# A change to a kernel

A Trainium2 kernel in raw Bass. Each change is traced through the code before it is run; then its result is given, and at the end why.

## The kernel

This version passes the check below. Parts that the changes do not touch are left out, as marked.

~~~python
import concourse.bass as bass
from concourse import mybir
from contextlib import ExitStack
P = 128
LANES = 16
def gps_layer(nc, N, E, x, src, dst, dst_next, base, gnn_w1, gnn_w2, gnn_par, mix_par, ffn_w, ffn_par, ffn_wr, ffn_br,
              ffn_bo, out):
    fp32, i32 = mybir.dt.float32, mybir.dt.int32
    bf16, i16, u8, f32r = mybir.dt.bfloat16, mybir.dt.int16, mybir.dt.uint8, mybir.dt.float32r
    ALU, ACT, AX = mybir.AluOpType, mybir.ActivationFunctionType, mybir.AxisListType
    D = gnn_w1.shape[3]
    FB = D // P
    L = gnn_w1.shape[0]
    X = ffn_wr.shape[2]
    HC = 32
    HEADS = D // HC
    NT = (N + P - 1) // P
    NP = NT * P
    CT = 7
    NC = NT // CT
    YP = (CT + 1) // 2
    CN = CT * P
    HN = CN // 2
    TA, TB = 4, 3
    FIRST_ROWS = [0, 2, 4, 7]
    NA, NB = TA * P, TB * P
# ... lines 27 to 29 left out
    S = NC
    ST = ET // S
    GJ = 4
# ... lines 33 to 36 left out
    UW = 512
# ... lines 38 to 44 left out
    BW, BWL = 24, 14
# ... lines 46 to 60 left out
    CA = 4
# ... lines 62 to 65 left out
    WARM = 8
    LG = ET // EJ
    REAL = (E + P - 1) // P
    EPS_LN, EPS_BN, EPS_STD, EPS_FFN = 1e-5, 1e-5, 1e-5, 1e-3
    assert NC * CT == NT and S * ST == ET and TA + TB == CT and GS % PJ == 0 and ST % PJ == 0 and AT % BJ == 0
    assert PAD < HN and HN <= 512 and N - (NT - 1) * P > 0 and UW <= 512 and HB[-1][1] == NT
    assert all((b - a) * BW <= 512 for a, b in HB) and W1G > NDG and W1G + 2 * NC - 4 >= (S - 1) * G1 + QS[1] + 2
    assert W1G + 2 * NC - 2 < N1 and HN >= P
    TG = [q * GJ for q in QS] + [GS + q * GJ for q in QD]
    assert all(b - a <= 14 and a % PJ == 0 for a, b in zip(TG, TG[1:] + [ST]))
    assert len({b - a for a, b in zip(QS, QS[1:])}) == 1 and len({b - a for a, b in zip(QD, QD[1:])}) == 1
    y_table = nc.dram_tensor("y_table", (NP, D), fp32).ap()
    adjacency = nc.dram_tensor("adjacency", (S, NC, P, CT * UW), u8).ap()
# ... lines 79 to 84 stand in the diff
    with ctx:
        def sb(name, shape, dt=fp32):
            return ctx.enter_context(nc.sbuf_tensor(name, shape, dt))
        def sem(name):
            return ctx.enter_context(nc.semaphore(name))
        X_BYTES, W_BYTES = NT * D * 4, 3 * X * FB * D * 4
        YC_BYTES, AC_BYTES, LD_BYTES = CT * 2 * D * 4, CA * UW * 4, CT * UW
        YC_AT = X_BYTES
        AC_AT = YC_AT + 2 * YC_BYTES
        LD_AT = AC_AT + (NAC - 1) * AC_BYTES
        BIG_BYTES = LD_AT + NL * LD_BYTES
        assert BIG_BYTES >= X_BYTES + W_BYTES and 2 * NT * UW <= X_BYTES
        BIG_AT = (nc.sbuf_base + 31) // 32 * 32
        BIG = sb("BIG", [P, BIG_BYTES // 4])
        def at(start, size, dt=fp32):
            assert start + size <= BIG_BYTES
            a = BIG[:, start // 4:(start + size) // 4]
            return a if dt == fp32 else a.bitcast(dt)
        def f32r_at(name, shape, address):
            return nc.alloc_sbuf_tensor_at(name, shape, f32r, offset=address)
# ... lines 105 to 110 stand in the diff
        Land = [at(LD_AT + k * LD_BYTES, LD_BYTES, u8).rearrange("p (t w) -> p t w", w=UW) for k in range(NL)]
        RB_BYTES, NRB = CT * D * 4, 3
        RB_AT = X_BYTES - NRB * RB_BYTES
        assert 2 * QUAD_BYTES + AC_BYTES <= RB_AT and NT * UW <= RB_AT and len(Ac) == NAC
        Rb = [at(RB_AT + i * RB_BYTES, RB_BYTES).rearrange("p (t f) -> p t f", f=D) for i in range(NRB)]
        Rx = at(0, RB_BYTES).rearrange("p (t f) -> p t f", f=D)
        Aclear = [at(i * NT * UW, NT * UW) for i in range(2)]
        Abuf = [at(i * NT * UW, NT * UW, u8).rearrange("p (h w) -> p h w", w=UW) for i in range(2)]
        place = [0]
        def temp(n, dt=fp32, width=4):
            start, place[0] = place[0], place[0] + n * width
            return at(start, n * width, dt)
# ... lines 123 to 128 left out
        xin = [temp(CT * D).rearrange("p (t f) -> p t f", f=D)]
# ... lines 130 to 143 left out
        Z = sb("Z", [P, FB * (NP + UW)])
        Zt = Z[:, :].rearrange("p (b n) -> p b n", b=FB)
        GS_BYTES = 2 * QUAD_BYTES
        G_AT = (nc.sbuf_base + 31) // 32 * 32
        G = sb("G", [P, (GS_BYTES + 2 * D * 4 + 3 * GJ * P * 4) // 4])
# ... lines 149 to 151 left out
        raw0 = [G[:, q * GJ * D:(q + 1) * GJ * D].rearrange("p (j f) -> p j f", j=GJ) for q in range(RQ0)]
        assert RQ0 * GJ * D * 4 <= GS_BYTES and RQ == 4
        grow = G[:, GS_BYTES // 4:GS_BYTES // 4 + 2 * D].rearrange("p (i f) -> p i f", i=2)
        onehot = f32r_at("onehot", [P, 2, GJ, P], G_AT + GS_BYTES + 2 * D * 4)
        onehotL = G[:, GS_BYTES // 4 + 2 * D + 2 * GJ * P:].rearrange("p (j n) -> p j n", j=GJ)
# ... lines 157 to 162 left out
        Tx = [rel[:, 0:HN], rest[:, 0:HN], idx[:, 0:HN].bitcast(fp32)]
        Th = [at(X_BYTES + W_BYTES + i * HN * 4, HN * 4) for i in range(3)]
        biased = [G[:, 2 * FB * CN + X * D + i * D:2 * FB * CN + X * D + (i + 1) * D] for i in range(2)]
        biased += [at(X_BYTES + W_BYTES + 3 * HN * 4, D * 4), sb("biased3", [P, D])[:, :]]
# ... lines 167 to 174 stand in the diff
        mvec = at(2 * MX_BYTES + 4 * D * 4, D * 4)
        mtot = at(2 * MX_BYTES + 5 * D * 4, D * 4).rearrange("p (b n) -> p b n", b=FB)
        msq = at(2 * QUAD_BYTES + AC_BYTES, TA * D * 4).rearrange("p (t f) -> p t f", f=D)
        assert 2 * MX_BYTES + 6 * D * 4 <= 2 * QUAD_BYTES and 2 * QUAD_BYTES + AC_BYTES + TA * D * 4 <= RB_AT
# ... lines 179 to 189 left out
        Wr = sb("Wr", [P, FB, X])
# ... lines 191 to 196 left out
        ident = sb("ident", [P, P])
# ... lines 198 to 205 left out
        lst = sb("lst", [P, CT, 6])
        lmv = sb("lmv", [P, CT, 2])
        lve = sb("lve", [P, CT])
        lsd = sb("lsd", [P, CT])
        lrs = sb("lrs", [P, CT])
        lsc, lsh = (sb(n, [P, 2, CT]) for n in ("lsc", "lsh"))
# ... lines 212 to 219 left out
        kvacc = sb("kvacc", [P, FB, P])
        mcol = sb("mcol", [P, 3, FB])
        wmx = sb("wmx", [P, 3, NT])
        wgt = sb("wgt", [P, NT, X])
        bank = [ctx.enter_context(nc.psum_tensor(f"bank{i}", [P, 512], fp32)) for i in range(8)]
        s_const, s_w1, s_w2, s_wf = (sem(f"s_{n}") for n in ("const", "w1", "w2", "wf"))
# ... lines 226 to 232 stand in the diff
        s_g0 = [sem(f"s_g0{q}") for q in range(RQ0)]
        s_g = [sem(f"s_g{q}") for q in range(RQ)]
        s_fl = [sem(f"s_fl{i}") for i in range(2)]
        s_ap = [sem(f"s_ap{k}") for k in range(NL)]
        s_stray = [sem(f"s_stray{i}") for i in range(EJ)]
        s_held = sem("s_held")
        s_pool, s_poolv, s_viol, s_prep, s_flag, s_fp, s_fpsq, s_map, s_sr, s_edge = (
            sem(f"s_{n}") for n in ("pool", "poolv", "viol", "prep", "flag", "fp", "fpsq", "map", "sr", "edge"))
        s_ln, s_lnsq, s_lsh, s_xn, s_tr, s_zx, s_zero = (
            sem(f"s_{n}") for n in ("ln", "lnsq", "lsh", "xn", "tr", "zx", "zero"))
        s_h, s_y, s_rc = (sem(f"s_{n}") for n in ("h", "y", "rc"))
        s_oh, s_gh, s_gl, s_mmq, s_ev, s_gt, s_add = (sem(f"s_{n}") for n in ("oh", "gh", "gl", "mmq", "ev", "gt", "add"))
        s_sh, s_sl, s_ac, s_dn, s_dad = (sem(f"s_{n}") for n in ("sh", "sl", "ac", "dn", "dad"))
        s_am, s_doh, s_dmm, s_aev = (sem(f"s_{n}") for n in ("am", "doh", "dmm", "aev"))
        s_lr, s_loh, s_lmm, s_lev, s_ltr, s_ladd = (sem(f"s_{n}") for n in ("lr", "loh", "lmm", "lev", "ltr", "ladd"))
        s_mone, s_mv, s_msq, s_kv, s_kvc, s_mf, s_mm = (
            sem(f"s_{n}") for n in ("mone", "mv", "msq", "kv", "kvc", "mf", "mm"))
        s_par, s_z1, s_z1e, s_bst, s_bn, s_bnsq, s_bnr, s_a1, s_z2, s_z2e = (
            sem(f"s_{n}") for n in ("par", "z1", "z1e", "bst", "bn", "bnsq", "bnr", "a1", "z2", "z2e"))
        s_h6, s_ftr, s_x2, s_logit, s_lgd, s_wv, s_wexp = (
            sem(f"s_{n}") for n in ("h6", "ftr", "x2", "logit", "lgd", "wv", "wexp"))
        s_fs = [sem(f"s_fs{i}") for i in range(2)]
        s_fx, s_ft = sem("s_fx"), sem("s_ft")
        s_fh, s_fe, s_fv, s_fo, s_fw, s_fb, s_fa = (sem(f"s_{n}") for n in ("fh", "fe", "fv", "fo", "fw", "fb", "fa"))
        block = ctx.enter_context(nc.Block())
        def hold(eng, s, value):
            eng.wait_ge(s, value)
            eng.sem_inc(s_held, 1)
        N_VIOL = 31
        N_PREP = 26
        N_LN = 2 * CT + 2
# ... lines 264 to 273 left out
        def first_layer(l):
            return isinstance(l, int) and l == 0
        def units(l):
            return DU0 if first_layer(l) else S
# ... lines 278 to 353 left out
        def dense_done(l, x_):
            if first_layer(l):
                return s_dn, x_ + 1
            if x_ < PRE:
                return s_dn, 2 * NBLK0 + (l - 1) * PRE + x_ + 1
            return s_mmq, quads_before(l) + STEP_OF[x_] + 1
# ... lines 360 to 380 left out
        def pair_tiles(m):
            return 2 if m < YP - 1 else CT - 2 * (YP - 1)
# ... lines 383 to 409 left out
        def _(sp):
            for c in range(2):
                sp.dma_start(xin[c], x_t[:, c * CT:(c + 1) * CT, :]).then_inc(s_x[c], LANES)
# ... lines 413 to 431 left out
            def load_rows(l, pos):
# ... lines 433 to 443 left out
                sp.dma_start(Rb[row_buffer(pos)], y_t[:, c * CT:(c + 1) * CT, :]).then_inc(s_rl[row_buffer(pos)], LANES)
            def load_block(l, k):
# ... lines 446 to 449 left out
                sp.dma_start(Land[k % NL].rearrange("p t w -> p (t w)"), adjacency[k % units(l), CHUNKS[k // units(l)]]
                             ).then_inc(s_ap[k % NL], LANES)
            def dense_loads(l):
                u = units(l)
# ... lines 454 to 457 left out
            def stray_indices(l):
                if first_layer(l):
                    sp.wait_ge(s_flag, 1)
                strays = sp.value_load(flag[0:1, 0:1], min_val=0, max_val=ET * P)
                with sp.If(strays):
# ... lines 463 to 471 stand in the diff
                if c + 2 < NC:
                    sp.wait_ge(s_xn, (c + 1) * CT)
                    sp.dma_start(xin[c % 2], x_t[:, (c + 2) * CT:(c + 3) * CT, :]).then_inc(s_x[c + 2], LANES)
                sp.wait_ge(s_zx, 2 * (c + 1))
                sp.dma_start(xn_cols[:, :, c * CN:(c + 1) * CN], Zt[:, :, c * CN:(c + 1) * CN]).then_inc(s_xt, LANES)
# ... lines 477 to 483 left out
            for pos in range(NRB):
                load_rows(0, pos)
            for k in range(NL - 1):
                load_block(0, k)
            sp.wait_ge(s_fl[0], (S + 1) // 2 * LANES)
# ... lines 489 to 494 stand in the diff
                    load_block(l, k)
                for c in range(NC):
# ... lines 497 to 502 stand in the diff
            with sp.Fori(L - 1, L) as l:
                layer(l)
            sp.wait_ge(s_sl, L * NC)
# ... lines 506 to 521 stand in the diff
                sp.wait_ge(s_fa, FA0 + (c + 1) * X * CT)
                sp.dma_start(out[ds(c * CN, CN), :].rearrange("(t p) f -> p t f", p=P),
                             Xrow[:, ds(c * CT, CT), :]).then_inc(s_out, LANES)
            sp.wait_ge(s_fa, FA0 + NC * X * CT)
            t0 = (NC - 1) * CT
            sp.dma_start(out[t0 * P:(NT - 1) * P, :].rearrange("(t p) f -> p t f", p=P),
                         Xrow[:, t0:NT - 1, :]).then_inc(s_out, LANES)
            sp.dma_start(out[(NT - 1) * P:N, :], Xrow[0:P - PAD, NT - 1, :]).then_inc(s_out, LANES)
            sp.wait_ge(s_out, (NC + 1) * LANES)
        @block.gpsimd
        def _(pool):
            nc.gpsimd.memset(ones[:, :], 1.0).then_inc(s_pool, 1)
            nc.gpsimd.memset(zero[:, :], 0.0).then_inc(s_pool, 1)
            nc.gpsimd.memset(ident[:, :], 0.0).then_inc(s_pool, 1)
            nc.gpsimd.memset(headmask[:, :], 1.0 / N).then_inc(s_pool, 1)
            nc.gpsimd.memset(kvacc[:, :, :], 0.0).then_inc(s_pool, 1)
            nc.gpsimd.iota(iota_i[:, :], [[1, P]], base=0, channel_multiplier=0).then_inc(s_pool, 1)
            nc.gpsimd.iota(wstart_i[:, :], [[P, NT]], base=0, channel_multiplier=0).then_inc(s_pool, 1)
            nc.gpsimd.iota(gmin_i, [[CN, S], [0, ST // PJ]], base=0, channel_multiplier=0).then_inc(s_pool, 1)
# ... lines 541 to 553 left out
            def edge_data():
# ... lines 555 to 562 left out
                nc.gpsimd.tensor_tensor(bad, dst_f, dnx_f, ALU.subtract).then_inc(s_edge, 1)
                hold(pool, s_edge, 5)
                same = dnx_f[:, 0:ET - 1]
                nc.gpsimd.tensor_tensor(same, dst_f[:, 0:ET - 1], dst_f[:, 1:ET], ALU.subtract).then_inc(s_edge, 1)
# ... lines 567 to 571 left out
                nc.gpsimd.tensor_tensor(same, same, outside[:, 0:ET - 1], ALU.mult).then_inc(s_edge, 1)
            def table_rows():
                hold(pool, s_viol, N_VIOL)
                nc.gpsimd.tensor_scalar(brow_f, idx[:, :], float(NT), None, ALU.mult).then_inc(s_map, 1)
                nc.gpsimd.tensor_scalar(dnx_f, dnx_i, float(1 - NT * P), None, ALU.mult).then_inc(s_map, 1)
# ... lines 577 to 581 left out
            def gather(l, n):
                rows, s_rows, _ = gathered(l, n)
# ... lines 584 to 627 left out
            def first_low_terms(l):
                hold(pool, s_sh, l * NC + 1)
                nc.gpsimd.tensor_tensor(Ych[0][:, 0:CA, 1, :], Rb[row_buffer(0)][:, 0:CA, :],
                                        Ych[0][:, 0:CA, 0, :].bitcast(fp32), ALU.subtract).then_inc(s_slp, 1)
# ... lines 632 to 635 left out
            def combined_weights(e, second, count):
# ... lines 637 to 639 left out
                add(s3, a(0, 0), a(1, 0), ALU.subtract).then_inc(s_fs[second], 1)
                hold(pool, s_fs[second], count + 1)
                add(s2, s1, a(0, 0), ALU.subtract).then_inc(s_fs[second], 1)
                hold(pool, s_fs[second], count + 3)
                add(s4, a(0, 1), s2, ALU.subtract).then_inc(s_fs[second], 1)
            def combined_inputs(b, t, s, count, last):
                add(t[0], b(0, 1), b(0, 0), ALU.subtract).then_inc(s, 1)
                hold(pool, s, count + 1)
                add(t[1], b(1, 1), t[0], ALU.subtract).then_inc(s, 1)
                add(b(0, 1), b(1, 1), b(0, 1), ALU.subtract).then_inc(s, 1)
                hold(pool, s, count + 2)
                last()
                add(t[2], b(1, 0), t[1], ALU.subtract).then_inc(s, 1)
# ... lines 653 to 686 left out
        def _(pe):
            mm, tr = nc.tensor.matmul, nc.tensor.transpose
            def transposes(q, rows, free):
                for k in range(CT):
                    pe.wait_ge(s_xn, q * CT + k + 1)
                    if k == 0:
                        free(0)
                    if k == TA:
                        free(1)
                    i = k if k < TA else k - TA
                    for b in range(FB):
                        last = tr(bank[(4 if k < TA else 6) + b][:, i * P:(i + 1) * P],
                                  rows[:, k, b * P:(b + 1) * P], ident[:, :])
                    if k in (TA - 1, CT - 1):
                        last.then_inc(s_tr, 1)
            def rows_of_h(l):
                for c in range(NC):
                    for m in range(YP):
# ... lines 705 to 709 left out
                        if c > 0:
                            pe.wait_ge(s_rc, ((l - 1) * NC + c - 1) * YP + m + 1)
# ... lines 712 to 717 left out
            def warm(n):
                for _ in range(n):
                    mm(bank[4][:, 0:2 * P], ones[:, :], ones[:, :].unsqueeze(1).broadcast_to([P, 2, P]), start=True, stop=True)
            def quad(l, n):
# ... lines 722 to 726 left out
                rows, s_rows, there = gathered(l, n)
# ... lines 728 to 764 left out
            def build_adjacency(B):
                u, q, i = B // BU, B % BU, B % BR
                d = pe.value_load(step_i[0:1, B:B + 1], min_val=0, max_val=BW - 1) if q else None
                for c, (h0, h1) in enumerate(HB):
                    dest = build_bank(B, c)[:, 0:(h1 - h0) * BW]
# ... lines 770 to 806 left out
            def dense_half(l, x_):
                k, h = x_ // 2, x_ % 2
                pos = k // units(l)
                if x_ == 1:
                    pe.wait_ge(s_sl, l * NC + 1)
                if h == 0:
                    if k == 0 and not first_layer(l):
                        pe.wait_ge(s_slp, l)
                    elif k % units(l) == 0:
                        pe.wait_ge(s_sl, l * NC + pos + 1)
# ... lines 817 to 826 left out
            def w1_part(l, i):
# ... lines 828 to 845 left out
                    pe.wait_ge(s_z1e, l * W1_PARTS + last + 1)
                for fo in range(FB):
                    for b in range(FB):
                        last = mm(z1_bank(h, fo)[:, 0:n1 - n0], W1[:, b, fo * P:(fo + 1) * P], Zt[:, b, n0:n1],
# ... lines 850 to 855 stand in the diff
                    dense_half(l, x_)
                for n in range(quads(l)):
                    if first_layer(l):
                        quad(l, n)
# ... lines 860 to 869 left out
                    else:
                        if w1_at(l, n) is not None:
                            w1_part(l, w1_at(l, n))
                        if n >= w1_step(W1_PARTS - 2):
                            warm(1)
                        quad(l, n)
                if not first_layer(l):
                    warm(1)
                group_columns(l, GROUP_OF[quads(l) - 1])
                if not first_layer(l):
                    warm(1)
                for i in w1_rest(l):
# ... lines 882 to 888 stand in the diff
                    for h in range(2):
                        if c > 0 and h == 0 or c == 0 and h == 1:
                            pe.wait_ge(s_a1, l * (NC + 2) + c + FB + h + (c > 0))
                        n0, n1 = half_cols(c, h)
                        if c > 0:
                            pe.wait_ge(s_z2e, l * HALVES + 2 * c + h - 1)
                        for fo in range(FB):
                            for b in range(FB):
                                if c == h == fo == 0:
                                    pe.wait_ge(s_a1, l * (NC + 2) + b + 1)
# ... lines 899 to 904 stand in the diff
                def free(a):
                    if c > 0:
                        pe.wait_ge(s_zx, 2 * (c - 1) + a + 1)
                return free
# ... lines 909 to 911 left out
            mm(bank[0][:, 0:2], ones[:, :], n_bad[:, :], start=True, stop=True).then_inc(s_viol, 1)
            transposes(NC - 1, xn2[(NC - 1) % 2], first_free(NC - 1))
            pe.wait_ge(s_zx, 2 * NC)
            pe.wait_ge(s_prep, N_PREP)
            mm(bank[0][:, 0:1], ones[:, :], n_out[:, :], start=True, stop=True).then_inc(s_prep, 1)
            pe.wait_ge(s_flag, 1)
            gather_stage(0)
            w2_stage(0)
            for l in range(1, L):
                rows_of_h(l)
                warm(WARM)
# ... lines 923 to 962 stand in the diff
                    b, t = lambda i, h: block_of(h1T, i, h), Th
                else:
                    b, t = lambda i, h: Zt[:, i, ds(c * CN + h * HN, HN)], Tx
                a = lambda i, j: We[:, second, e, j, i * P:(i + 1) * P]
# ... lines 967 to 969 left out
                for i, name in enumerate(PRODUCTS):
# ... lines 971 to 985 left out
                    mm(product_bank(e, second, name)[:, 0:HN], w, x_, start=True, stop=True).then_inc(s_fh, 1)
# ... lines 987 to 995 left out
            pe.wait_ge(s_wf, 3 * X * LANES)
            pe.wait_ge(s_lgd, NC)
# ... lines 998 to 1011 left out
        def _(act):
            af = nc.scalar.activation
            def ln_sqrt(q):
                act.wait_ge(s_ln, q * N_LN + 2 * CT + 1)
                af(lsd[:, :], lve[:, :], ACT.Sqrt).then_inc(s_lnsq, 1)
            def evict_transposed(q, c, free):
                for a, (n, off, b0) in enumerate(((NA, 0, 4), (NB, NA, 6))):
                    act.wait_ge(s_tr, q * 2 + a + 1)
                    free(a)
                    for b in range(FB):
                        last = nc.scalar.copy(Zt[:, b, c * CN + off:c * CN + off + n], bank[b0 + b][:, 0:n])
                    last.then_inc(s_zx, 1)
            def affine(c, func, s, n0=0, n1=CN, each=False):
                for b in range(FB):
                    z = Zt[:, b, c * CN + n0:c * CN + n1]
                    last = af(z, z, func, bias=bsh[:, b:b + 1], scale=bsc[:, b:b + 1])
                    if each or b == FB - 1:
                        last.then_inc(s, 1)
            def rows_of_h():
                for a, b in zip(FIRST_ROWS, FIRST_ROWS[1:]):
                    affine(0, ACT.Relu, s_h, a * P, b * P)
                for c in range(1, NC):
                    affine(c, ACT.Relu, s_h)
# ... lines 1035 to 1040 stand in the diff
                    act.wait_ge(s_rc, ((l - 1) * NC + CHUNKS[pos] + 1) * YP)
                nc.scalar.copy(Ych[pos % 2][:, :, 0, :], Rb[row_buffer(pos)]).then_inc(s_sh, 1)
            def quad_high(l, n):
                rows, s_rows, there = gathered(l, n)
                act.wait_ge(s_rows, there)
                if n >= RQ:
                    act.wait_ge(s_mmq, quads_before(l) + n - RQ + 1)
                nc.scalar.copy(Gsp[n % RQ][:, 0:tiles(n), 0, :], rows[:, 0:tiles(n), :])
                if n > 0 or not (isinstance(l, int) and l == 1):
                    act.wait_ge(s_gl, (l - 1) * N1 + n)
                for j in range(0, tiles(n), 2):
                    last = nc.scalar.copy(quad_bank(j), rows[:, j:j + 2, :])
                last.then_inc(s_gh, 1)
            def cast_half(l, x_):
# ... lines 1055 to 1058 left out
                if x_ >= NAC:
                    act.wait_ge(*dense_done(l, x_ - NAC))
# ... lines 1061 to 1072 left out
            def bn_sqrt(n):
                act.wait_ge(s_bn, n * N_BN + FB)
                af(bsd[:, :], bmv[:, :, 1], ACT.Sqrt, bias=eps_bn[:, 0:1]).then_inc(s_bnsq, 1)
# ... lines 1076 to 1100 left out
            def mixing(i):
                act.wait_ge(s_mv, i * N_MV + 5)
                m = (SETS[i][2] - SETS[i][1]) * HEADS
                af(mh[:, 2, 0:m], mh[:, 1, 0:m], ACT.Sqrt, scale=1.0 / (HC - 1)).then_inc(s_msq, 1)
# ... lines 1105 to 1158 left out
            def normalised(c):
                ln_sqrt(c)
                act.wait_ge(s_lsh, c + 1)
                if c >= 2:
                    act.wait_ge(s_tr, 2 * (c - 1))
                    act.wait_ge(s_xs[c % 2], c // 2 * LANES)
                for k in range(CT):
                    af(xn2[c % 2][:, k, :], xin[c % 2][:, k, :], ACT.Identity, bias=lsh[:, c % 2, k:k + 1],
                       scale=lsc[:, c % 2, k:k + 1]).then_inc(s_xn, 1)
                act.wait_ge(s_xn, (c + 1) * CT)
                act.dma_start(y_t[:, c * CT:(c + 1) * CT, :], xn2[c % 2]).then_inc(s_xs[c % 2], LANES)
            normalised(0)
            for c in range(NC):
# ... lines 1172 to 1174 left out
                if c == 2:
                    act.wait_ge(s_fp, 2)
                    af(fsc[:, :, :, :], fsc[:, :, :, :], ACT.Sqrt).then_inc(s_fpsq, 1)
            for b in range(FB):
                last = nc.scalar.copy(Zt[:, b, NP:NP + UW], zero[:, 0:1].broadcast_to([P, UW]))
# ... lines 1180 to 1183 left out
            w2_stage(0, True)
            for l in range(1, L):
                w2_stage(l - 1, False)
                rows_of_h()
# ... lines 1188 to 1202 stand in the diff
                dest = (h1T, h2T)[second]
                act.wait_ge(s_fh, product(n, second, "p1"))
                nc.scalar.copy(block_of(dest, 1, 1), product_bank(e, second, "p1")[:, 0:HN]).then_inc(s_fe, 1)
                for j, (name, i, h) in enumerate((("c11", 0, 0), ("c22", 1, 1), ("c12", 0, 1), ("c21", 1, 0))):
                    between(j)
                    act.wait_ge(s_fv, summed(n, second, name))
                    x_ = block_of(dest, i, h)
                    af(x_, x_, ACT.Relu, bias=fsh[:, second, e, i:i + 1], scale=fsc[:, second, e, i:i + 1]).then_inc(s_fe, 1)
            def bias_shares(c, e, k):
                act.wait_ge(s_fb, (c * X + e) * CT + k + 1 - NSH + FB0)
                nc.scalar.mul(biased[(e * CT + k) % NSH], bo_b[:, e, :], wgt[:, ds(c * CT + k, 1), e]).then_inc(s_fw, 1)
# ... lines 1214 to 1233 left out
        def _(dve):
            V = nc.vector
            tt, tsc, stt = V.tensor_tensor, V.tensor_scalar, V.scalar_tensor_tensor
# ... lines 1237 to 1239 left out
            def steps(s, start, total):
                n = [0]
                def step(ins):
                    n[0] += 1
                    assert n[0] <= total
# ... lines 1245 to 1265 stand in the diff
                    dve.wait_ge(s_yd[c % NRB], stored(l, before))
                for m in range(YP):
                    n = pair_tiles(m)
                    dve.wait_ge(s_y, ((l - 1) * NC + c) * YP + m + 1)
                    V.tensor_copy(row_place(c)[0][:, 2 * m:2 * m + n, :], bank[m][:, 0:n * D].rearrange(
                        "p (t f) -> p t f", f=D)).then_inc(s_rc, 1)
            def low_terms(l, pos):
                dve.wait_ge(s_sh, l * NC + pos + 1)
                for i in range(0 if first_layer(l) or pos > 0 else CA, CT):
                    last = tt(Ych[pos % 2][:, i, 1, :], Rb[row_buffer(pos)][:, i, :],
                              Ych[pos % 2][:, i, 0, :].bitcast(fp32), ALU.subtract)
                last.then_inc(s_sl, 1)
            def quad_low(l, n):
                dve.wait_ge(s_gh, (l - 1) * N1 + n + 1)
                for j in range(0, tiles(n), 2):
                    last = tt(Gsp[n % RQ][:, j:j + 2, 1, :], quad_bank(j), Gsp[n % RQ][:, j:j + 2, 0, :].bitcast(fp32),
                              ALU.subtract)
# ... lines 1283 to 1290 left out
            def build_one_hots(B):
# ... lines 1292 to 1295 left out
                for j in range(n):
                    t = first + j
                    tsc(srcoh[:, i, j, :], iota16[:, 0:P], slo[:, t:t + 1], None, ALU.is_equal).then_inc(s_doh, 1)
                    tsc(wide[:, i, j, :], iota16[:, :], key[:, t:t + 1], None, ALU.is_equal).then_inc(s_doh, 1)
# ... lines 1300 to 1335 left out
            def mix_matrix():
# ... lines 1337 to 1352 left out
                last.then_inc(s_mm, 1)
# ... lines 1354 to 1373 left out
            def add_dense(l, k, groups):
                u = k % units(l)
                first = dve.value_load(sb_i[0:1, u:u + 1], min_val=0, max_val=N - 1)
                dve.wait_ge(*dense_done(l, 2 * k + 1))
                if groups or not first_layer(l):
                    dve.wait_ge(s_add, groups_before(l) + groups)
                for b in range(FB):
# ... lines 1381 to 1383 left out
                    tt(win, win, bank[2 * (k % 2) + b][:, 0:UW], ALU.add).then_inc(s_dad, 1)
            def part_stats(k, n0, n1):
                for b in range(FB):
                    V.bn_stats(bst[:, b, k, :], Zt[:, b, n0:min(n1, N)]).then_inc(s_bst, 1)
            def bank_stats(k, h, n, there, value, l, second):
                parts = (W1_PARTS, HALVES)[second]
                for b in range(FB):
                    dve.wait_ge(there, value + b + 1)
                    V.bn_stats(bst[:, b, k, :], z1_bank(h, b)[:, 0:n]).then_inc(s_bst, 1)
                    hold(dve, s_bst, (l * (W1_PARTS + HALVES) + W1_PARTS + second * HALVES - 1) * FB + b + 1)
                    V.bn_aggr(bmv[:, b, :], bst[:, b, 0:parts, :].rearrange("p a s -> p (a s)")).then_inc(s_bn, 1)
# ... lines 1395 to 1401 left out
            def general_pass(l):
                strays = dve.value_load(flag[0:1, 0:1], min_val=0, max_val=ET * P)
                with dve.If(strays):
                    with dve.Fori(0, LG) as g:
                        with dve.Fori(0, NT) as w:
                            n = (l * LG + g) * NT + w
                            V.tensor_scalar(relL[:, :], rest[:, ds(g * EJ, EJ)], wstart[:, ds(w, 1)], None,
                                            ALU.subtract).then_inc(s_lr, 1)
# ... lines 1410 to 1414 left out
                            V.tensor_copy(grow[:, 0, :], bank[7][:, 0:D]).then_inc(s_lev, 1)
# ... lines 1416 to 1477 left out
            def bn_coefficients(l, second):
# ... lines 1479 to 1481 left out
                step(tt(bmu[:, :], bmv[:, :, 0], parl[:, o, :], ALU.add))
                step(tt(bmu[:, :], parl[:, o, :], bmu[:, :], ALU.subtract))
                dve.wait_ge(s_bnsq, n + 1)
                step(V.reciprocal(brs[:, :], bsd[:, :]))
                step(tt(bsc[:, :], brs[:, :], parl[:, o + 1, :], ALU.mult))
# ... lines 1487 to 1494 stand in the diff
                            dve.wait_ge(s_z2e, l * HALVES + 2 * c + h + 1)
                            part_stats(2 * c + h, *half_cols(c, h))
                        else:
                            bank_stats(2 * c + h, h, N - half_cols(c, h)[0], s_z2, (l * HALVES + 2 * c + h) * FB, l, 1)
                bn_coefficients(l, 1)
            def layer_parameters(l):
                if not first_layer(l):
                    dve.wait_ge(s_bnr, 2 * l)
                V.tensor_copy(parl[:, :, :], par[:, ds(l, 1), :, :].rearrange("p l k b -> p (l k) b")).then_inc(s_par, 1)
                hold(dve, s_par, l + 1)
# ... lines 1505 to 1525 stand in the diff
            def group_windows():
                dve.wait_ge(s_edge, 2)
                step(V.tensor_copy(gmin_f, gmin_i))
                early = sections(gmin_f)[:, :, 0:TG[1] // PJ]
                step(tsc(early, early, float(CN), 0.0, ALU.subtract, ALU.max))
                late = sections(gmin_f)[:, S - 1, TG[GPS - 1] // PJ:GS // PJ]
                step(tsc(late, late, float(LAST_PART), None, ALU.max))
                for a, b, n in ((0, GS, GPS), (GS, ST, len(QD))):
# ... lines 1534 to 1536 left out
                    step(tt(six(gb_f), firsts.unsqueeze(3).broadcast_to([P, S, n, m // PJ]), six(gmin_f), ALU.max))
                    rest_ = slice((a + n * m) // PJ, b // PJ)
                    step(tt(sections(gb_f)[:, :, rest_], sections(brow_f)[:, :, a + (n - 1) * m:a + (n - 1) * m + 1].broadcast_to(
                        [P, S, (b - a - n * m) // PJ]), sections(gmin_f)[:, :, rest_], ALU.max))
                last_ = sections(gb_f)[:, S - 1, 0:GS // PJ]
                step(tsc(last_, last_, float((NC - 1) * CN + HN - P), None, ALU.min))
# ... lines 1543 to 1575 left out
            def ffn_roots():
                for i in range(2):
                    tsc(fsc[:, i, :, :], fpar[:, 5 * i + 4, :, :], EPS_FFN, None, ALU.add).then_inc(s_fp, 1)
            def ffn_parameters():
# ... lines 1580 to 1586 left out
                for i in range(2):
                    tt(fsh[:, i, :, :], fsh[:, i, :, :], fpar[:, 5 * i + 2, :, :], ALU.add).then_inc(s_fp, 1)
# ... lines 1589 to 1636 left out
            V.tensor_copy(flag[:, :], bank[0][:, 0:1]).then_inc(s_flag, 1)
# ... lines 1638 to 1641 left out
            dve.wait_ge(s_tr, 2 * NC)
# ... lines 1643 to 1648 left out
            for l in range(1, L):
                layer_parameters(l)
                for c in range(NC):
                    copy_rows(l, c)
                gather_stage(l)
# ... lines 1654 to 1681 stand in the diff
            over = lambda a: a.unsqueeze(2).broadcast_to([P, NT, X])
            dve.wait_ge(s_lgd, NC)
            step(V.tensor_reduce(wmx[:, 0, :], wgt[:, :, :], AX.X, ALU.max))
            step(tt(wgt[:, :, :], wgt[:, :, :], over(wmx[:, 0, :]), ALU.subtract))
            dve.wait_ge(s_wexp, 1)
            step(V.tensor_reduce(wmx[:, 1, :], wgt[:, :, :], AX.X, ALU.add))
            step(V.reciprocal(wmx[:, 2, :], wmx[:, 1, :]))
            step(tt(wgt[:, :, :], wgt[:, :, :], over(wmx[:, 2, :]), ALU.mult))
            def hidden(n, e, second):
                dest = (h1T, h2T)[second]
                c11, c12, c21, c22 = (block_of(dest, i, h) for i in range(FB) for h in range(2))
                def plus(name, to, a, needs, product_):
# ... lines 1694 to 1698 left out
                    tt(to, a, product_bank(e, second, product_)[:, 0:HN], ALU.add).then_inc(s_fv, 1)
# ... lines 1700 to 1727 left out
def kernel(**inputs):
# ... lines 1729 to 1732 left out
    N, D = a["x"].shape
    E = a["src"].shape[0]
    L = a["L0_gnn_W1"].shape[0]
    X = a["L0_ffn_W1"].shape[0]
    FB = D // P
    NP = -(-N // P) * P
# ... lines 1739 to 1779 left out
~~~

## The check

Each version is built for the chip and then run in the instruction-level simulator with its race detector on. The run must end, and the outputs must be finite and agree with the reference within bounds. A version can fail by a data race, a semaphore race, a deadlock, NaN or inf, wrong values, a read of memory that it has not written, or a refusal by the build. The simulator fills memory that was never written with NaN and refuses most reads of bytes that still belong to an earlier tile. The race detector takes semaphore waits and drains, with what follows from them, as order. Queue order serves between TensorE's matmuls and transposes, except in the row-tile case below; on another engine it does not order a compute instruction's write after an earlier compute instruction's read, whatever the distance. It also counts as data races, when nothing orders them, two engines on one PSUM bank and 32-partition quadrant, reads included; two matmuls from different row tiles of one tiling mode into one bank and quadrant; and two Pool instructions in which different Q7 cores both read or both write the same 16 partitions, the cores being counted from each operand's start partition. A wait on an engine's compute instruction covers its earlier compute instructions. Most reads of SBUF or PSUM bytes last written under another tensor's name are refused, padding included.

## Change 1, to the kernel above

~~~diff
--- before.py
+++ after.py
@@ -79,6 +79,7 @@
     xn_cols = nc.dram_tensor("xn_cols", (P, FB, NP), fp32).ap()
     x_t = x.rearrange("(t p) f -> p t f", p=P)
     y_t = y_table.rearrange("(p t) f -> p t f", p=P)
+    x_mixed = nc.dram_tensor("x_mixed", (NP, D), fp32).ap().rearrange("(p t) f -> p t f", p=P)
     src_rows = nc.dram_tensor("src_rows", (P, ET), i32).ap()
     ds = bass.ds
     ctx = ExitStack()
@@ -105,6 +106,9 @@
         Xrow = at(0, X_BYTES).rearrange("p (t f) -> p t f", f=D)
         We = at(X_BYTES, W_BYTES).rearrange("p (k e b f) -> p k e b f", k=3, e=X, b=FB)
         Ych = [f32r_at(f"Ych{i}", [P, CT, 2, D], BIG_AT + YC_AT + i * YC_BYTES) for i in range(2)]
+        mixq = at(YC_AT + YC_BYTES, FB * CN * 4).rearrange("p (b n) -> p b n", b=FB)
+        xq = at(YC_AT + YC_BYTES + FB * CN * 4, CT * D * 4).rearrange("p (t f) -> p t f", f=D)
+        assert FB * CN * 4 + CT * D * 4 <= YC_BYTES
         QUAD_BYTES = GJ * 2 * D * 4
         Ac = [f32r_at(f"Ac{i}", [P, CA, UW], BIG_AT + a)
               for i, a in enumerate((AC_AT, AC_AT + AC_BYTES, 2 * QUAD_BYTES))]
@@ -167,8 +171,8 @@
         h1T = G[:, 0:FB * CN].rearrange("p (b n) -> p b n", b=FB)
         h2T = G[:, FB * CN + X * D:2 * FB * CN + X * D].rearrange("p (b n) -> p b n", b=FB)
         bo_b = G[:, FB * CN:FB * CN + X * D].rearrange("p (e f) -> p e f", e=X)
-        xn = G[:, 6144 - CT * D:6144].rearrange("p (t f) -> p t f", f=D)
-        mixin = [G[:, i * FB * CN:(i + 1) * FB * CN].rearrange("p (b n) -> p b n", b=FB) for i in range(2)]
+        xnb = [G[:, i * CT * D:(i + 1) * CT * D].rearrange("p (t f) -> p t f", f=D) for i in range(2)]
+        mixin = G[:, 2 * CT * D:2 * CT * D + FB * CN].rearrange("p (b n) -> p b n", b=FB)
         MW, MX_BYTES = D + 2, TA * (D + 2) * 4
         mxc = [at(i * MX_BYTES, MX_BYTES).rearrange("p (t f) -> p t f", f=MW) for i in range(2)]
         mrow = at(2 * MX_BYTES, 4 * D * 4).rearrange("p (k f) -> p k f", k=4)
@@ -226,7 +230,8 @@
         s_x = [sem(f"s_xc{c}") for c in range(NC)]
         s_bo, s_xt, s_mp, s_lix, s_out = (sem(f"s_{n}") for n in ("bo", "xt", "mp", "lix", "out"))
         s_xs = [sem(f"s_xs{i}") for i in range(2)]
-        s_mixin = [sem(f"s_mixin{i}") for i in range(2)]
+        s_mixin = sem("s_mixin")
+        s_xpl, s_xp, s_xpa, s_xps = (sem(f"s_{n}") for n in ("xpl", "xp", "xpa", "xps"))
         s_yd = [sem(f"s_yd{i}") for i in range(NRB)]
         s_rl = [sem(f"s_rl{i}") for i in range(NRB)]
         s_yx, s_slp = sem("s_yx"), sem("s_slp")
@@ -463,9 +468,19 @@
                     with sp.Fori(0, LG) as g:
                         sp.wait_ge(s_ladd, 1 + (l * LG + g) * NT)
                         sp.dma_start(idxL[:, :], src_rows[:, ds(g * EJ, EJ)]).then_inc(s_lix, LANES)
+            def mix_loads(l):
+                sp.wait_ge(*dense_done(l, 2 * units(l) * (NC - 1) - 1))
+                if not first_layer(l):
+                    sp.wait_ge(s_xps, l * LANES)
+                sp.dma_start(mixq, xn_cols[:, :, ds(l * CN, CN)]).then_inc(s_xpl, LANES)
+                sp.dma_start(xq, x_t[:, ds(l * CT, CT), :]).then_inc(s_xpl, LANES)
+            def store_mixed(l):
+                sp.wait_ge(s_xpa, l + 1)
+                sp.dma_start(x_mixed[:, ds(l * CT, CT), :], xq).then_inc(s_xps, LANES)
             def load_weights(l):
                 sp.wait_ge(s_z1, (W1_PARTS + l) * FB)
                 sp.dma_start(W1[:, :, :], gnn_w1[ds(l + 1, 1)].rearrange("l p b f -> (l p) b f")).then_inc(s_w1, LANES)
+                store_mixed(l)
                 sp.wait_ge(s_z2, (l + 1) * HALVES * FB)
                 sp.dma_start(W2[:, :, :], gnn_w2[ds(l + 1, 1)].rearrange("l p b f -> (l p) b f")).then_inc(s_w2, LANES)
             for c in range(NC):
@@ -489,6 +504,7 @@
             load_block(0, NL - 1)
             sp.dma_start(mrow, mix_par.partition_broadcast(P)).then_inc(s_mp, LANES)
             dense_loads(0)
+            mix_loads(0)
             load_weights(0)
             def layer(l):
                 for k in range(NL):
@@ -497,6 +513,7 @@
                     store_rows(l, c)
                 stray_indices(l)
                 dense_loads(l)
+                mix_loads(l)
             with sp.Fori(1, L - 1) as l:
                 layer(l)
                 load_weights(l)
@@ -506,16 +523,16 @@
             sp.wait_ge(s_sh, L * NC)
             sp.wait_ge(s_mmq, quads_before(L))
             sp.wait_ge(s_dn, 2 * NBLK0 + (L - 1) * PRE)
+            sp.dma_start(mixin, xn_cols[:, :, (NC - 1) * CN:NC * CN]).then_inc(s_mixin, LANES)
+            store_mixed(L - 1)
             for c in range(NC):
-                sp.dma_start(Xrow[:, c * CT:(c + 1) * CT, :], x_t[:, c * CT:(c + 1) * CT, :]).then_inc(s_x[c], LANES)
-            for c in range(NC):
-                if c >= 2:
-                    sp.wait_ge(s_ftr, (c - 1) * CT)
-                sp.dma_start(mixin[c % 2], xn_cols[:, :, c * CN:(c + 1) * CN]).then_inc(s_mixin[c % 2], LANES)
-                if c == 1:
-                    for k in range(3):
-                        for e in range(X):
-                            sp.dma_start(We[:, k, e, :, :], ffn_w[k, e]).then_inc(s_wf, LANES)
+                if c < L:
+                    sp.wait_ge(s_xps, (c + 1) * LANES)
+                sp.dma_start(Xrow[:, c * CT:(c + 1) * CT, :], (x_mixed if c < L else x_t)[:, c * CT:(c + 1) * CT, :]
+                             ).then_inc(s_x[c], LANES)
+            for k in range(3):
+                for e in range(X):
+                    sp.dma_start(We[:, k, e, :, :], ffn_w[k, e]).then_inc(s_wf, LANES)
             sp.wait_ge(s_logit, NC)
             sp.dma_start(bo_b, ffn_bo.partition_broadcast(P)).then_inc(s_bo, LANES)
             with sp.Fori(0, NC - 1) as c:
@@ -850,6 +867,16 @@
                                   start=(b == 0), stop=(b == FB - 1))
                     if z1_done(l, i)[0] is s_z1:
                         last.then_inc(s_z1, 1)
+            def mixed_rows(l):
+                pe.wait_ge(s_xpl, (l + 1) * 2 * LANES)
+                if first_layer(l):
+                    pe.wait_ge(s_mm, 1)
+                for k in range(CT):
+                    for b in range(FB):
+                        i = k % 2 * D + b * P
+                        last = mm(bank[4 + k // 2][:, i:i + P], mixq[:, b, k * P:(k + 1) * P], kvacc[:, b, :],
+                                  start=True, stop=True)
+                last.then_inc(s_xp, 1)
             def gather_stage(l):
                 general_pass(l)
                 for x_ in halves_before(l):
@@ -882,7 +909,7 @@
                     w1_part(l, i)
                     if first_layer(l) and i == 1:
                         mix_totals()
-                warm(WARM)
+                mixed_rows(l)
             def w2_stage(l):
                 hold(pe, s_w2, (l + 1) * LANES)
                 for c in range(NC):
@@ -899,6 +926,7 @@
                                 last = mm(bank[2 * h + fo][:, 0:HN], W2[:, b, fo * P:(fo + 1) * P],
                                           Zt[:, b, n0:n1], start=(b == 0), stop=(b == FB - 1))
                             last.then_inc(s_z2, 1)
+                pe.wait_ge(s_xpa, l + 1)
                 warm(WARM)
             pe.wait_ge(s_pool, N_POOL)
             def first_free(c):
@@ -923,40 +951,54 @@
                 hold(pe, s_rc, l * NC * YP)
                 gather_stage(l)
                 w2_stage(l)
-            def rows_x2(c):
-                pe.wait_ge(s_h6, c + 1)
-                pe.wait_ge(s_mixin[c % 2], (c // 2 + 1) * LANES)
-                for k in range(CT):
-                    T = c * CT + k
-                    if T >= 4:
-                        pe.wait_ge(s_x2, T - 3)
+            def rows_x2(c, m):
+                if m == 0:
+                    pe.wait_ge(s_h6, c + 1)
+                    if c == NC - 1:
+                        pe.wait_ge(s_mixin, LANES)
+                if c > 0:
+                    pe.wait_ge(s_x2, (c - 1) * YP + m + 1)
+                for i in range(pair_tiles(m)):
+                    k = 2 * m + i
                     for b in range(FB):
-                        dest = bank[T % 4][:, b * P:(b + 1) * P]
-                        mm(dest, Zt[:, b, T * P:(T + 1) * P], ident[:, :], start=True, stop=False)
-                        last = mm(dest, mixin[c % 2][:, b, k * P:(k + 1) * P], kvacc[:, b, :], start=False, stop=True)
-                    last.then_inc(s_ftr, 1)
-            def logits(c):
-                pe.wait_ge(s_zx, 2 * NC + 2 * c + 2)
-                for k in range(CT):
+                        dest, h6 = bank[m][:, i * D + b * P:i * D + (b + 1) * P], Zt[:, b, c * CN + k * P:c * CN + (k + 1) * P]
+                        if c < L:
+                            last = tr(dest, h6, ident[:, :])
+                        else:
+                            mm(dest, h6, ident[:, :], start=True, stop=False)
+                            last = mm(dest, mixin[:, b, k * P:(k + 1) * P], kvacc[:, b, :], start=False, stop=True)
+                last.then_inc(s_ftr, 1)
+            def logits(c, m):
+                if m == 0:
+                    pe.wait_ge(s_zx, 2 * NC + 2 * c + 2)
+                for k in range(2 * m, 2 * m + pair_tiles(m)):
                     T = c * CT + k
                     for b in range(FB):
                         last = mm(bank[7][:, NB + k * X:NB + (k + 1) * X], Zt[:, b, T * P:(T + 1) * P], Wr[:, b, :],
                                   start=(b == 0), stop=(b == FB - 1))
-                last.then_inc(s_logit, 1)
-            def xn2_stage(c):
+                if m == YP - 1:
+                    last.then_inc(s_logit, 1)
+            def xn2_columns(c):
                 def free(a):
                     if c > 0:
                         pe.wait_ge(s_zx, 2 * NC + 2 * (c - 1) + a + 1)
-                        if a == 1:
-                            pe.wait_ge(s_lgd, c)
-                transposes(NC + c, xn, free)
-                logits(c)
+                        if a == 1 and c > 1:
+                            pe.wait_ge(s_lgd, c - 1)
+                transposes(NC + c, xnb[c % 2], free)
             pe.wait_ge(s_mm, 1)
-            rows_x2(0)
-            for c in range(NC - 1):
-                rows_x2(c + 1)
-                xn2_stage(c)
-            xn2_stage(NC - 1)
+            for c in range(2):
+                for m in range(YP):
+                    rows_x2(c, m)
+            for c in range(NC):
+                xn2_columns(c)
+                for m in range(YP):
+                    if c + 2 < NC:
+                        rows_x2(c + 2, m)
+                    if c > 0:
+                        logits(c - 1, m)
+            pe.wait_ge(s_lgd, NC - 1)
+            for m in range(YP):
+                logits(NC - 1, m)
             def hidden(c, e, second):
                 n = c * X + e
                 if second:
@@ -1035,6 +1077,8 @@
             def high_terms(l, pos):
                 if pos >= 2:
                     act.wait_ge(*dense_done(l, (pos - 1) * 2 * units(l) - 1))
+                if pos == 1 and not first_layer(l):
+                    act.wait_ge(s_xps, l * LANES)
                 if first_layer(l) or pos >= NRB:
                     act.wait_ge(s_rl[row_buffer(pos)], loaded(l, pos))
                 else:
@@ -1188,15 +1232,22 @@
                 gather_stage(l)
                 w2_stage(l, True)
             w2_stage(L - 1, False)
-            def xn2_stage(c):
+            def normalised_x2(c):
                 ln_sqrt(NC + c)
-                act.wait_ge(s_ftr, (c + 1) * CT)
+                act.wait_ge(s_lsh, NC + c + 1)
+                if c >= 2:
+                    act.wait_ge(s_tr, 2 * (NC + c - 1))
+                for k in range(CT):
+                    af(xnb[c % 2][:, k, :], Xrow[:, c * CT + k, :], ACT.Identity, bias=lsh[:, c % 2, k:k + 1],
+                       scale=lsc[:, c % 2, k:k + 1]).then_inc(s_xn, 1)
+            for c in range(3):
+                affine(c, ACT.Identity, s_h6)
+            for c in range(NC):
+                normalised_x2(c)
+                if c + 3 < NC:
+                    affine(c + 3, ACT.Identity, s_h6)
+                act.wait_ge(s_ftr, (c + 1) * YP)
                 evict_transposed(NC + c, c, lambda a: None)
-            affine(0, ACT.Identity, s_h6)
-            for c in range(NC - 1):
-                affine(c + 1, ACT.Identity, s_h6)
-                xn2_stage(c)
-            xn2_stage(NC - 1)
             act.wait_ge(s_wv, 2)
             af(wgt[:, :, :], wgt[:, :, :], ACT.Exp).then_inc(s_wexp, 1)
             def hidden(n, e, second, between):
@@ -1245,21 +1296,6 @@
                     ins.then_inc(s, 1)
                     hold(dve, s, start + n[0])
                 return step
-            def layer_norm(q, rows, dest, free):
-                for k in range(CT):
-                    V.bn_stats(lst[:, k, :], rows(k)).then_inc(s_ln, 1)
-                for k in range(CT):
-                    hold(dve, s_ln, q * N_LN + k + 1)
-                    V.bn_aggr(lmv[:, k, :], lst[:, k, :]).then_inc(s_ln, 1)
-                dve.wait_ge(s_ln, q * N_LN + 2 * CT)
-                tsc(lve[:, :], lmv[:, :, 1], EPS_LN, None, ALU.add).then_inc(s_ln, 1)
-                dve.wait_ge(s_lnsq, q + 1)
-                V.reciprocal(lrs[:, :], lsd[:, :]).then_inc(s_ln, 1)
-                dve.wait_ge(s_ln, (q + 1) * N_LN)
-                free()
-                for k in range(CT):
-                    tsc(dest[:, k, :], rows(k), lmv[:, k, 0:1], lrs[:, k:k + 1], ALU.subtract,
-                        ALU.mult).then_inc(s_xn, 1)
             def copy_rows(l, c):
                 before = max((k for k in range(c) if k != NRB and k % NRB == c % NRB), default=None)
                 if c != NRB and before is not None:
@@ -1487,8 +1523,16 @@
                 for b in range(FB):
                     last = stt(bsh[:, b:b + 1], bmu[:, b:b + 1], bsc[:, b:b + 1], parl[:, o + 2, b:b + 1], ALU.mult, ALU.add)
                 last.then_inc(s_bnr, 1)
+            def add_mixed(l):
+                dve.wait_ge(s_xp, l + 1)
+                for m in range(YP):
+                    n = pair_tiles(m)
+                    rows = xq[:, 2 * m:2 * m + n, :]
+                    last = tt(rows, rows, bank[4 + m][:, 0:n * D].rearrange("p (t f) -> p t f", f=D), ALU.add)
+                last.then_inc(s_xpa, 1)
             def w2_stage(l):
                 bn_coefficients(l, 0)
+                add_mixed(l)
                 for c in range(NC):
                     for h in range(2):
                         if 2 * c + h < HALVES - 1:
@@ -1505,21 +1549,24 @@
             dve.wait_ge(s_pool, N_POOL)
             V.tensor_copy(iota[:, :], iota_i[:, :]).then_inc(s_poolv, 1)
             V.tensor_copy(wstart[:, :], wstart_i[:, :]).then_inc(s_poolv, 1)
+            def norm_terms(q, rows):
+                for k in range(CT):
+                    V.bn_stats(lst[:, k, :], rows(k)).then_inc(s_ln, 1)
+                for k in range(CT):
+                    hold(dve, s_ln, q * N_LN + k + 1)
+                    V.bn_aggr(lmv[:, k, :], lst[:, k, :]).then_inc(s_ln, 1)
+                dve.wait_ge(s_ln, q * N_LN + 2 * CT)
+                tsc(lve[:, :], lmv[:, :, 1], EPS_LN, None, ALU.add).then_inc(s_ln, 1)
+                i = q % NC % 2
+                if q % NC >= 2:
+                    dve.wait_ge(s_xn, (q - 1) * CT)
+                dve.wait_ge(s_lnsq, q + 1)
+                V.reciprocal(lsc[:, i, :], lsd[:, :]).then_inc(s_ln, 1)
+                dve.wait_ge(s_ln, (q + 1) * N_LN)
+                stt(lsh[:, i, :], lmv[:, :, 0], -1.0, lsc[:, i, :], ALU.mult, ALU.mult).then_inc(s_lsh, 1)
             def first_norm(c):
                 dve.wait_ge(s_x[c], LANES)
-                for k in range(CT):
-                    V.bn_stats(lst[:, k, :], xin[c % 2][:, k, :]).then_inc(s_ln, 1)
-                for k in range(CT):
-                    hold(dve, s_ln, c * N_LN + k + 1)
-                    V.bn_aggr(lmv[:, k, :], lst[:, k, :]).then_inc(s_ln, 1)
-                dve.wait_ge(s_ln, c * N_LN + 2 * CT)
-                tsc(lve[:, :], lmv[:, :, 1], EPS_LN, None, ALU.add).then_inc(s_ln, 1)
-                if c >= 2:
-                    dve.wait_ge(s_xn, (c - 1) * CT)
-                dve.wait_ge(s_lnsq, c + 1)
-                V.reciprocal(lsc[:, c % 2, :], lsd[:, :]).then_inc(s_ln, 1)
-                dve.wait_ge(s_ln, (c + 1) * N_LN)
-                stt(lsh[:, c % 2, :], lmv[:, :, 0], -1.0, lsc[:, c % 2, :], ALU.mult, ALU.mult).then_inc(s_lsh, 1)
+                norm_terms(c, lambda k: xin[c % 2][:, k, :])
             sections = lambda a: a.rearrange("p (u t) -> p u t", u=S)
             part = lambda a: ((sections(a)[:, :, 0:BP], BW), (sections(a)[:, :, BP:BU], BWL))
             step = steps(s_viol, 0, N_VIOL)
@@ -1654,28 +1701,21 @@
                 w2_stage(l)
             def rows_x2(c):
                 dve.wait_ge(s_x[c], 2 * LANES)
-                for k in range(CT):
-                    T = c * CT + k
-                    dve.wait_ge(s_ftr, T + 1)
-                    tt(Xrow[:, T, :], Xrow[:, T, :], bank[T % 4][:, 0:D], ALU.add).then_inc(s_x2, 1)
-            def norm_x2(c):
-                def free():
-                    if c > 0:
-                        dve.wait_ge(s_tr, 2 * (NC + c))
-                hold(dve, s_x2, (c + 1) * CT)
-                layer_norm(NC + c, lambda k: Xrow[:, c * CT + k, :], xn, free)
+                for m in range(YP):
+                    n = pair_tiles(m)
+                    dve.wait_ge(s_ftr, c * YP + m + 1)
+                    rows = Xrow[:, c * CT + 2 * m:c * CT + 2 * m + n, :]
+                    tt(rows, rows, bank[m][:, 0:n * D].rearrange("p (t f) -> p t f", f=D), ALU.add).then_inc(s_x2, 1)
+                hold(dve, s_x2, (c + 1) * YP)
             def take_logits(c):
                 dve.wait_ge(s_logit, c + 1)
                 tt(wgt[:, c * CT:(c + 1) * CT, :], bank[7][:, NB:NB + CT * X].rearrange("p (t e) -> p t e", e=X),
                    br[:, :].unsqueeze(1).broadcast_to([P, CT, X]), ALU.add).then_inc(s_lgd, 1)
-            rows_x2(0)
-            norm_x2(0)
-            rows_x2(1)
-            for c in range(1, NC - 1):
-                norm_x2(c)
-                take_logits(c - 1)
-                rows_x2(c + 1)
-            norm_x2(NC - 1)
+            for c in range(NC):
+                rows_x2(c)
+                norm_terms(NC + c, lambda k: Xrow[:, c * CT + k, :])
+                if c >= 2:
+                    take_logits(c - 2)
             take_logits(NC - 2)
             take_logits(NC - 1)
             step = steps(s_wv, 0, 5)
~~~

### Trace

1. Hunks in order.
 - DRAM `x_mixed`.
 - `mixq` and `xq` in the bytes of `Ych[1]`.
 - In `G`, `xnb[0..1]` and one `mixin` replace `xn` and two.
 - Semaphores `s_mixin`, `s_xpl`, `s_xp`, `s_xpa`, `s_xps`.
 - SP: `mix_loads`, `store_mixed`, their calls, tail loads of `Xrow` from `x_mixed`.
 - PE: `mixed_rows` on banks 4 to 7 in place of `warm`, a wait on `s_xpa`, and a tail of `rows_x2(c, m)`, `logits(c, m)`, `xn2_columns(c)`.
 - ACT: a wait on `s_xps` in `high_terms`, and `normalised_x2`.
 - DVE: `layer_norm` goes, `add_mixed` and `norm_terms` come, tail order changes.

2. Sizes. The 2 by 2 products and `mtot` fit FB = 2, D = 256; CT = 7, CN = 896, NA = 512, NB = 384, YP = 4. `mixq` is 7168 B and `xq` 7168 B, together 14336 = YC_BYTES. In `G`, `xnb` takes words 0 to 3584 and `mixin` 3584 to 5376, of 4096 + 512 + 1536 = 6144. All fit. `c < L` against `c == NC - 1` fits L = NC - 1; with a smaller L some chunk reads `mixin` wrongly. The shapes are not printed; the code's form suggests L = NC - 1.

3. May `mixq` be loaded over live `Ych[1]`? `mix_loads` waits `dense_done(l, 2 * units(l) * (NC - 1) - 1)`, the last half of position NC-2. With NC odd that is the last user of `Ych[1]`, and position NC-1 uses `Ych[0]`. In the next layer ACT waits `s_xps, l * LANES` at pos 1 before writing. That store follows `s_xpa`, DVE's add, which follows `s_xp`, the PE reads of `mixq`. `mixq` and `xq` are written and read under BIG; `Ych` is rewritten under its own name. Closed for odd NC; NC is not printed.

4. Counts of the mixing. `s_xpl` gets 2*16 per layer and PE waits `(l + 1) * 2 * LANES`: 32, 64. `s_xp`, `s_xpa` go to l+1; `s_xps` l+1 times 16. SP waits `s_xps, l * LANES` before reloading `xq`. For l = 0 PE waits `s_mm, 1`; whether DVE calls `mix_matrix` before `w2_stage(0)` stands in left-out lines.

5. PSUM of `mixed_rows`: bank `4 + k // 2`, columns `k % 2 * 256 + b * 128`; k = 0 gives bank 4, k = 3 bank 5 at 256, k = 6 bank 7 at 0. The second stage uses `bank[2 * h + fo]`, 0 to 3, so `add_mixed` can run beside it. `warm` in bank 4 waits `s_xpa, l + 1`. ACT's later writes of quad banks follow `s_bn`, increments that DVE issues after `add_mixed`. Nothing open in the printed part.

6. `norm_terms` counts: 7 + 7 + 1 + 1 = 16 = N_LN. `lsc[:, i]` for q = NC + 2 waits `s_xn, (NC + 1) * CT`, chunk 0 of the tail normalised, the last reader of slot 0. `lmv` is read by the final `stt`; the next `bn_aggr` holds on a later `bn_stats`, whose completion covers the `stt`. ACT waits `s_lsh, NC + c + 1`. These agree.

7. `xnb` reuse: ACT at c = 2 waits `s_tr, 2 * (NC + 1)`, the end of transposes NC+0. `bo_b` lands in `G` after `s_logit` reaches NC, which covers PE's earlier transposes. `mixin` is loaded after `s_mmq` reaches all quads, so `Gsp` and `onehot` are done. Zt: ACT waits `s_ftr, (c + 1) * YP` before evicting xn2 over the columns `rows_x2(c)` reads. These close.

8. Does the tail progress? PE does `rows_x2` 0 and 1, needing `s_h6` 2; ACT does three affines first. At PE c = 1, `rows_x2(3, 0)` needs `s_h6` 4, which ACT gives after `normalised_x2(0)`, and `s_x2` 9, from DVE `rows_x2(2)`. With NC = 5, at c = 2 `rows_x2(4)` needs `s_h6` 5, given after `normalised_x2(1)`. `free(1)` at c = 2 needs `s_lgd` 1, from `take_logits(0)` after `norm_terms(NC+2)`, whose logits PE issued at c = 1. No cycle.

9. Take three uses of bank 7 in the tail. PE `transposes` writes `bank[6 + b][:, i * P:...]` for k = 4..6, so bank 7 columns 0 to 384. ACT `evict_transposed` reads `bank[b0 + b][:, 0:n]` with b0 = 6, b = 1, n = 384. PE `logits` writes `bank[7][:, NB + k * X:...]` from column 384. Is the logits write ordered against ACT's read?
 - Before, `xn2_stage(c)` ran `transposes` of c, then `logits(c)` behind `s_zx >= 2 * NC + 2 * c + 2`. That is the eviction of the same c, so ACT had left bank 7.
 - Now PE issues `xn2_columns(c)` and then `logits(c - 1, m)`, whose wait is `s_zx >= 2 * NC + 2 * (c - 1) + 2 = 2 * NC + 2c`.

10. Trip c = 1: transposes NC+1 end with `s_tr` = 2NC + 4. PE then waits `s_h6` 4, `s_x2` 9, and for `logits(0, 0)` `s_zx >= 2NC + 2`, eviction of chunk 0, already required by `free(1)`. ACT, released by `s_tr` 2NC + 4, reads bank 7 for chunk 1 and only then raises `s_zx` to 2NC + 4. `s_h6` 4 is raised before evict 0, and `s_x2` 9 comes from DVE without the eviction of chunk 1. No edge from ACT's read to the matmul.

11. Reverse edge? ACT's eviction waits `s_tr` and `s_ftr, (c + 1) * YP`. For c = 1 both are raised by PE instructions before `logits(0)`. Last trip c = NC-1: no `rows_x2` remains, so `logits(NC-2, 0..3)` follows the transposes at once, while ACT starts the eviction on the same `s_tr`. No edge either way.

12. The columns differ, 0 to 384 against 384 onward, but the partitions are all 128. The Trainium skill's PSUM page states that a TensorE write and a ScalarE read on one bank and quadrant collide even at disjoint columns. DVE's `take_logits(NC - 2)`, released by `s_logit` NC-1, likewise reads bank 7 with nothing against ACT's eviction of chunk NC-1. `s_lgd` guards only PE's later writes.

13. Weighing: the mixing path and the rotation of `xnb`, `lsc` and `lsh` hold, apart from left-out lines on `mix_matrix` and unprinted shapes. The bank 7 pair is unordered on every tail trip from c = 1, in fully printed code. The forecast is a data race reported as a bank conflict between PE's `logits(c - 1)` and ACT's eviction of chunk c.

Verdict before the run: it fails with a data race (chance of passing: 5 in 100).

### Result

The version failed with a data race.

~~~text
RaceCondition: Single-core race (core 0)
WRITE(G) without proper synchronization with prior op WRITE(G) that updates s_mixin to 16, but this WRITE only waited on s_mixin >= 0. The prior op is SDMA packets on HWDGE queue of SP (qSPDynamicHW) engines 0,1,2,3,4,5,6,7,8,9,10,11,12,13,14,15 (#400 on engine 0).
Prior Instruction I-943 :  SP DMACopy wait:S[s_dn]>=86 out=[dt.float32@G_set+3584:[[6144, 128], [896, 2], [1, 896]]] in=[dt.float32@xn_cols_set+5376:[[6272, 256], [1, 1], [1, 896]]] queue=qSPDynamicHW mode=Copy oob_is_err=True cce_op=AluOpType.bypass single_packet=False ant_dge_precooked=False  update:S[s_mixin]+=16
Current Instruction I-61972 : DVE TensorReduce wait:S[s_mmq]>=589 out=[dt.float32@G_set+4352:[[6144, 128], [1, 256]]] in=[dt.float32@bank5_set:[[512, 128], [1, 256], [256, 2]]] op=AluOpType.add axis=AxisListType.X  update:S[s_ev]++1
~~~

## Trying a fix

SP's load of `mixin` writes words 3584 to 5375 of `G`; DVE's TensorReduce writes 4352 to 4607 after `s_mmq>=589`, with no wait on `s_mixin`. With D = 256, `grow` starts at 4096, so the reduction fills `grow[:, 1, :]`. SP waits for `s_mmq` to reach `quads_before(L)`, which ends the quad matmuls but not the eviction and reads of `grow`. The new `mixin` line reaches past `Gsp`; the old buffers ended at 3584. Placing `mixin` at word 0 keeps it where those SP waits suffice and costs no wait. `xnb` can follow it: ACT writes it only after the last layer. Another missing order, found in step 9, also needs mending: `logits(c - 1)` must follow ACT's eviction of chunk c from bank 7.

~~~diff
--- before.py
+++ after.py
@@ -172,6 +172,6 @@
         h2T = G[:, FB * CN + X * D:2 * FB * CN + X * D].rearrange("p (b n) -> p b n", b=FB)
         bo_b = G[:, FB * CN:FB * CN + X * D].rearrange("p (e f) -> p e f", e=X)
-        xnb = [G[:, i * CT * D:(i + 1) * CT * D].rearrange("p (t f) -> p t f", f=D) for i in range(2)]
-        mixin = G[:, 2 * CT * D:2 * CT * D + FB * CN].rearrange("p (b n) -> p b n", b=FB)
+        mixin = G[:, 0:FB * CN].rearrange("p (b n) -> p b n", b=FB)
+        xnb = [G[:, FB * CN + i * CT * D:FB * CN + (i + 1) * CT * D].rearrange("p (t f) -> p t f", f=D) for i in range(2)]
         MW, MX_BYTES = D + 2, TA * (D + 2) * 4
         mxc = [at(i * MX_BYTES, MX_BYTES).rearrange("p (t f) -> p t f", f=MW) for i in range(2)]
@@ -971,5 +971,5 @@
             def logits(c, m):
                 if m == 0:
-                    pe.wait_ge(s_zx, 2 * NC + 2 * c + 2)
+                    pe.wait_ge(s_zx, 2 * NC + 2 * min(c + 2, NC))
                 for k in range(2 * m, 2 * m + pair_tiles(m)):
                     T = c * CT + k
~~~

`mixin` now ends at word 1792, inside `Gsp`, and `xnb` now ends at 5376, where `mixin` ended before, so space is unchanged. `bo_b` overlaps `xnb[0]`, whose PE reads precede `s_logit` NC. `logits(c - 1)` waits for `s_zx` 2NC + 2c + 2; that eviction needs only transposes and `rows_x2(c)` issued earlier, so no cycle appears. `s_lgd` already orders DVE's reads of bank 7 before PE's later writes, and the new `s_zx` count, passed on by `s_logit`, puts `take_logits(NC - 2)` behind ACT's eviction of chunk NC-1. The remaining risk is an unseen tail hazard in left-out lines, which the first message could have hidden. Chance of passing: 77 in 100.

The patched version passed the check.

The run confirms the patch as a whole; it was not run on a chip. Neither hunk ran alone, so the bank 7 wait is not proven needed. Moving `mixin` cures the reported race, and the new `s_zx` count gives up the overlap of `logits(c - 1)` with the eviction of chunk c. Waiting for `s_xpa` at L before the load would be another place to mend.

## Why change 1 failed

The rule comes from the code and the message: a DMA and another engine's compute instruction that write the same bytes need a wait between them, and matmuls being done does not mean that their sums have been evicted. Before the change both `mixin` buffers lay in words 0 to 3584, clear of `grow`, so SP's wait on the last matmuls was enough. A chip would be harmed too (not run): nothing in the code holds the DMA against DVE, so either the partial sum or the mixing input can be overwritten.

The trace in hindsight. Right outcome, wrong cause: steps 9 to 12 decided it on bank 7, which the message does not name. That pair was unordered in the printed code, and the patched version orders it, but no run tested it alone.

Step 7 is false: "so `Gsp` and `onehot` are done ... These close" leaves out `grow`, and `s_mmq` does not show `onehot` done either, since in left-out lines DVE writes it once more with no order against the load. Step 13's "the mixing path ... hold" fails for the same load. Step 2 checked that the views "fit", not what they overlapped.

Step 8 took "With NC = 5"; the message's 6272 columns over 896 give 7, and its finding is unchanged. That odd 7 settles the doubt in step 3. Steps 4 and 5 rested partly on left-out lines.

To carry over. When a change moves a DMA destination inside a shared tensor, list every view whose words it now covers, and require the DMA to be ordered after the last writes and reads of those words, evictions from PSUM included, and not only after the matmuls that feed them.
